# Tighter piece spacing in the second neighbour pass: a third inv/degree slot, shorter load-ahead, an earlier store and a reordered sync queue

A Trainium2 kernel in raw Bass, reviewed for correctness before it was run.

## The reference

~~~python
import numpy as np
import jax
import jax.numpy as jnp
def _softmax(x, axis=-1):
    return jax.nn.softmax(x, axis=axis)
def _gelu(x):
    return jax.nn.gelu(x, approximate=True)
def _silu(x):
    return jax.nn.silu(x)
def _sigmoid(x):
    return jax.nn.sigmoid(x)
def _layernorm(x, axis=-1, eps=1e-05):
    m = jnp.mean(x, axis=axis, keepdims=True)
    v = jnp.var(x, axis=axis, keepdims=True)
    return (x - m) / jnp.sqrt(v + eps)
def _scatter_add(tgt, idx, src, axis=0):
    return tgt.at[idx].add(src)
def _segment_sum(src, seg, n):
    return jax.ops.segment_sum(src, seg, n)
kernel_name = 'mk_gnn_resnorm_d2_gnn_r8_17d0fb'
def setup_inputs(seed: int=0):
    np.random.seed(seed)
    _w = jnp.asarray
    def _rec_inputs():
        import jax
        import jax.numpy as jnp
        _gk = jax.random.key(seed)
        x = -0.0003713 + 1 * jax.random.normal(jax.random.fold_in(_gk, 1), (12500, 128), jnp.float32)
        src = jax.random.randint(jax.random.fold_in(_gk, 2), (400000,), 0, 12500, jnp.int32)
        dst = jnp.minimum((12500 * jax.random.uniform(jax.random.fold_in(_gk, 3), (400000,)) ** 2.0).astype(jnp.int32), 99999)
        _o = jnp.argsort(dst, stable=True)
        src = src[_o]
        dst = dst[_o]
        edge_attr_64 = 0.000102155 + 1.00015 * jax.random.normal(jax.random.fold_in(_gk, 12), (400000, 64), jnp.float32)
        edge_weight = jax.random.uniform(jax.random.fold_in(_gk, 14), (400000,), jnp.float32, 0.0, 0.999999)
        return (x, src, dst, edge_attr_64, edge_weight)
    x, src, dst, edge_attr_64, edge_weight = _rec_inputs()
    def _L0_gnn_setup():
        import jax, jax.numpy as jnp
        import numpy as np
        N_NODES = 12500
        N_EDGES = 200000
        IN_FEATS = 128
        HIDDEN = 150
        NUM_OUT = 128
        def _mean_agg(h, src, dst, deg_inv):
            summed = jax.ops.segment_sum(h[src], dst, num_segments=N_NODES)
            return summed * deg_inv[:, None]
        def _sage_conv(h, src, dst, deg_inv, W_self, W_neigh, b):
            h_neigh = _mean_agg(h, src, dst, deg_inv)
            return h @ W_self + h_neigh @ W_neigh + b
        key = jax.random.key(seed)
        ks = jax.random.split(key, 9)
        x = jax.random.normal(ks[0], (N_NODES, IN_FEATS), dtype=jnp.float32)
        src = jax.random.randint(ks[1], (N_EDGES,), 0, N_NODES, dtype=jnp.int32)
        dst = jax.random.randint(ks[2], (N_EDGES,), 0, N_NODES, dtype=jnp.int32)
        def lin(k, fan_in, fan_out):
            bound = 1.0 / np.sqrt(fan_in)
            return jax.random.uniform(k, (fan_in, fan_out), jnp.float32, -bound, bound)
        W_self1 = lin(ks[3], IN_FEATS, HIDDEN)
        W_neigh1 = lin(ks[4], IN_FEATS, HIDDEN)
        b1 = jnp.zeros((HIDDEN,), jnp.float32)
        W_self2 = lin(ks[5], HIDDEN, NUM_OUT)
        W_neigh2 = lin(ks[6], HIDDEN, NUM_OUT)
        b2 = jnp.zeros((NUM_OUT,), jnp.float32)
        return {'x': x, 'src': src, 'dst': dst, 'W_self1': W_self1, 'W_neigh1': W_neigh1, 'b1': b1, 'W_self2': W_self2, 'W_neigh2': W_neigh2, 'b2': b2}
    _L0_gnn_all = _L0_gnn_setup()
    _L0_gnn_in = {k: v for k, v in _L0_gnn_all.items() if k in ('W_self1', 'W_neigh1', 'b1', 'W_self2', 'W_neigh2', 'b2')}
    del _L0_gnn_all
    def _L1_gnn_setup():
        import jax, jax.numpy as jnp
        import numpy as np
        N_NODES = 12500
        N_EDGES = 62500
        IN_CH = 128
        EDGE_CH = 64
        def _glorot(key, shape):
            fan_in, fan_out = (shape[0], shape[1])
            lim = (6.0 / (fan_in + fan_out)) ** 0.5
            return jax.random.uniform(key, shape, jnp.float32, -lim, lim)
        key = jax.random.key(seed)
        ks = jax.random.split(key, 14)
        x = jax.random.normal(ks[0], (N_NODES, IN_CH), jnp.float32)
        edge_index = jax.random.randint(ks[1], (2, N_EDGES), 0, N_NODES, jnp.int64)
        edge_attr = jax.random.normal(ks[2], (N_EDGES, EDGE_CH), jnp.float32)
        timestamps = jax.random.uniform(ks[3], (N_EDGES,), jnp.float32)
        We1 = _glorot(ks[4], (EDGE_CH, 2 * EDGE_CH))
        be1 = jnp.zeros((2 * EDGE_CH,), jnp.float32)
        We2 = _glorot(ks[5], (2 * EDGE_CH, IN_CH))
        be2 = jnp.zeros((IN_CH,), jnp.float32)
        Wt = _glorot(ks[6], (1, IN_CH))
        bt = jnp.zeros((IN_CH,), jnp.float32)
        Wn1 = _glorot(ks[7], (2 * IN_CH, IN_CH))
        bn1 = jnp.zeros((IN_CH,), jnp.float32)
        Wn2 = _glorot(ks[8], (IN_CH, IN_CH))
        bn2 = jnp.zeros((IN_CH,), jnp.float32)
        return {'x': x, 'edge_index': edge_index, 'edge_attr': edge_attr, 'timestamps': timestamps, 'We1': We1, 'be1': be1, 'We2': We2, 'be2': be2, 'Wt': Wt, 'bt': bt, 'Wn1': Wn1, 'bn1': bn1, 'Wn2': Wn2, 'bn2': bn2}
    _L1_gnn_all = _L1_gnn_setup()
    _L1_gnn_in = {k: v for k, v in _L1_gnn_all.items() if k in ('We1', 'be1', 'We2', 'be2', 'Wt', 'bt', 'Wn1', 'bn1', 'Wn2', 'bn2')}
    del _L1_gnn_all
    return {'x': x, 'src': src, 'dst': dst, 'edge_attr_64': edge_attr_64, 'edge_weight': edge_weight, 'L0_gnn_W_self1': _L0_gnn_in['W_self1'], 'L0_gnn_W_neigh1': _L0_gnn_in['W_neigh1'], 'L0_gnn_b1': _L0_gnn_in['b1'], 'L0_gnn_W_self2': _L0_gnn_in['W_self2'], 'L0_gnn_W_neigh2': _L0_gnn_in['W_neigh2'], 'L0_gnn_b2': _L0_gnn_in['b2'], 'L1_gnn_We1': _L1_gnn_in['We1'], 'L1_gnn_be1': _L1_gnn_in['be1'], 'L1_gnn_We2': _L1_gnn_in['We2'], 'L1_gnn_be2': _L1_gnn_in['be2'], 'L1_gnn_Wt': _L1_gnn_in['Wt'], 'L1_gnn_bt': _L1_gnn_in['bt'], 'L1_gnn_Wn1': _L1_gnn_in['Wn1'], 'L1_gnn_bn1': _L1_gnn_in['bn1'], 'L1_gnn_Wn2': _L1_gnn_in['Wn2'], 'L1_gnn_bn2': _L1_gnn_in['bn2']}
def reference(x, src, dst, edge_attr_64, edge_weight, L0_gnn_W_self1, L0_gnn_W_neigh1, L0_gnn_b1, L0_gnn_W_self2, L0_gnn_W_neigh2, L0_gnn_b2, L1_gnn_We1, L1_gnn_be1, L1_gnn_We2, L1_gnn_be2, L1_gnn_Wt, L1_gnn_bt, L1_gnn_Wn1, L1_gnn_bn1, L1_gnn_Wn2, L1_gnn_bn2):
    import jax
    import jax.numpy as jnp
    def _L0_gnn_ref(x, src, dst, W_self1, W_neigh1, b1, W_self2, W_neigh2, b2):
        import jax, jax.numpy as jnp
        import numpy as np
        N_NODES = 12500
        N_EDGES = 200000
        IN_FEATS = 128
        HIDDEN = 150
        NUM_OUT = 128
        def _mean_agg(h, src, dst, deg_inv):
            summed = jax.ops.segment_sum(h[src], dst, num_segments=N_NODES)
            return summed * deg_inv[:, None]
        def _sage_conv(h, src, dst, deg_inv, W_self, W_neigh, b):
            h_neigh = _mean_agg(h, src, dst, deg_inv)
            return h @ W_self + h_neigh @ W_neigh + b
        deg = jax.ops.segment_sum(jnp.ones((src.shape[0],), x.dtype), dst, num_segments=N_NODES)
        deg_inv = jnp.where(deg > 0, 1.0 / jnp.maximum(deg, 1.0), 0.0)
        h = _sage_conv(x, src, dst, deg_inv, W_self1, W_neigh1, b1)
        h = jax.nn.relu(h)
        h = _sage_conv(h, src, dst, deg_inv, W_self2, W_neigh2, b2)
        return h
    def _L1_gnn_ref(x, edge_index, edge_attr, timestamps, We1, be1, We2, be2, Wt, bt, Wn1, bn1, Wn2, bn2):
        import jax, jax.numpy as jnp
        import numpy as np
        N_NODES = 12500
        N_EDGES = 62500
        IN_CH = 128
        EDGE_CH = 64
        def _glorot(key, shape):
            fan_in, fan_out = (shape[0], shape[1])
            lim = (6.0 / (fan_in + fan_out)) ** 0.5
            return jax.random.uniform(key, shape, jnp.float32, -lim, lim)
        ts = timestamps[:, None]
        ef = jax.nn.relu(edge_attr @ We1 + be1) @ We2 + be2
        tw = jax.nn.sigmoid(ts @ Wt + bt)
        ef = ef * tw
        row, col = (edge_index[0], edge_index[1])
        combined = jnp.concatenate([x[row], ef], axis=1)
        msg = jax.nn.relu(combined @ Wn1 + bn1) @ Wn2 + bn2
        out = jax.ops.segment_sum(msg, col, num_segments=x.shape[0])
        return out + x
    edge_index = jnp.stack([src, dst])
    x = _layernorm(x + _L0_gnn_ref(x, src, dst, L0_gnn_W_self1, L0_gnn_W_neigh1, L0_gnn_b1, L0_gnn_W_self2, L0_gnn_W_neigh2, L0_gnn_b2), axis=-1)
    x = _layernorm(x + _L1_gnn_ref(x, edge_index, edge_attr_64, edge_weight, L1_gnn_We1, L1_gnn_be1, L1_gnn_We2, L1_gnn_be2, L1_gnn_Wt, L1_gnn_bt, L1_gnn_Wn1, L1_gnn_bn1, L1_gnn_Wn2, L1_gnn_bn2), axis=-1)
    return x
_drawn_inputs = setup_inputs
def setup_inputs(seed=0):
    import zlib
    import numpy as np
    out = dict(_drawn_inputs(seed))
    spreads = {'L0_gnn_b1': (0.0, 0.1),
     'L0_gnn_b2': (0.0, 0.1),
     'L1_gnn_be1': (0.0, 0.377),
     'L1_gnn_be2': (0.0, 0.1),
     'L1_gnn_bt': (0.0, 0.748),
     'L1_gnn_bn1': (0.0, 0.1),
     'L1_gnn_bn2': (0.0, 0.1)}
    factors = {'edge_weight': 8.0, 'L0_gnn_W_neigh1': 2.978, 'L1_gnn_Wt': 8.0}
    for name, (base, spread) in spreads.items():
        noise = np.random.default_rng([zlib.crc32(name.encode()), seed]).standard_normal(out[name].shape)
        drawn = base * np.exp(spread * noise) if base else spread * noise
        out[name] = jnp.asarray(drawn.astype(out[name].dtype))
    for name, factor in factors.items():
        out[name] = (out[name] * factor).astype(out[name].dtype)
    return out
~~~

## The kernel before

This version passed the check below.

Parts that the change does not touch are left out, as marked.

~~~python
from contextlib import ExitStack
from math import sqrt
import concourse.bass as bass
from concourse import mybir
FP32 = mybir.dt.float32
BF16 = mybir.dt.bfloat16
I32 = mybir.dt.int32
ALU = mybir.AluOpType
ACT = mybir.ActivationFunctionType
AX = mybir.AxisListType
ds = bass.ds
P = 128
TILES = 5
GROUP = TILES * P
UNROLL = 5
BODY = UNROLL * TILES
WIN = 64
HALF = GROUP // 2
AHEAD = 3
PARTS = 2
PIECE = PARTS * P
ROWS = 125
EPS = 1e-5
WIDEST = 5
RING = 8
SPACING = 5
PIECE_STEPS = 15
CHUNK = 7
SPLITS = 3
XCHUNKS = 3
HOTS, LOWS, BUILDS = 10, 20, 3
HOTS_SECOND, LOWS_SECOND, BUILDS_SECOND = 8, 10, 2
DEPTH_FIRST, DEPTH_SECOND, DEPTH = 10, 8, 10
EDGES_AHEAD, EDGES_RING = 4, 8
WINDOW_HOTS = 4
LOADS = 2
HIDS, GATES, GATEDS = 3, 4, 3
THIRD_STEPS = 10
SOON = 25
CARRY_MAX = 128.0
class Names:
    pass
def wait_for(eng, sem, count):
    if isinstance(count, int) and count < 1:
        return
    eng.wait_ge(sem, count)
def make_plan(m, begin, end, blocks, flat, units_by, widths, before=None):
    plan = Names()
    tiles = m.E // P
    plan.begin, plan.end, plan.tiles, plan.flat = begin, end, end - begin, flat
    plan.groups = (tiles - end) // TILES
    plan.first_group = end // TILES
    plan.his = m.PIECES * PARTS
    plan.chunks = plan.his // CHUNK
    assert plan.chunks * CHUNK == plan.his and begin % BODY == 0 and end % BODY == 0 and (tiles - end) % BODY == 0
    plan.loaded = before.blocks if before else 0
    plan.blocks = plan.loaded + blocks
    low, high = (begin / tiles) ** 2, (end / tiles) ** 2
    edges_of = [round(tiles * sqrt(low + (high - low) * b / blocks)) for b in range(blocks + 1)]
    plan.block_at = (before.block_at[:-1] if before else []) + edges_of
    assert plan.block_at[plan.loaded] == begin and plan.block_at[-1] == end
    plan.built = range(plan.loaded, plan.blocks)
    plan.units = []
    for b in plan.built:
        for tile in range(plan.block_at[b], plan.block_at[b + 1]):
            width = next(w for until, w in widths if tile < until)
            plan.units += [(tile - begin, o, min(width - o, WIDEST), b) for o in range(0, width, WIDEST)]
    plan.widest = max(o + w for _, o, w, _ in plan.units)
    plan.clear_of = P - plan.widest
    plan.unit_end = {b: sum(1 for unit in plan.units if unit[3] <= b) for b in plan.built}
    plan.sums = flat * PIECE + WIN + RING * PIECE + WIN
    def cost(unit):
        _, o, w, b = unit
        return w * plan.his * 1.75 + (1150 + 44000 / (plan.block_at[b + 1] - plan.block_at[b]) if o == 0 else 600)
    total, done, plan.slot_of = sum(cost(unit) for unit in plan.units), 0.0, []
    for unit in plan.units:
        plan.slot_of.append(int(done / total * units_by))
        done += cost(unit)
    plan.block_end = {b: plan.slot_of[plan.unit_end[b] - 1] + 2 for b in plan.built}
    plan.product_by = {}
    if before:
        ends = [4] + [plan.block_end[b] for b in plan.built]
        left = list(range(plan.loaded))
        for j, from_ in enumerate(ends):
            now = [plan.built[j - 1]] if j else []
            while left and len(now) < 2 and j < blocks:
                now.append(left.pop(0))
            length = (ends[j + 1] - from_) // len(now) - 2 if j < blocks else 7
            for i, b in enumerate(now):
                plan.product_by[b] = (from_ + i * (length + 2), length)
        assert not left
    else:
        for b in plan.built:
            from_ = plan.block_end[b]
            plan.product_by[b] = (from_, min(26, plan.block_end[b + 1] - from_ - 2) if b + 1 < plan.blocks else 9)
    plan.products = sorted(plan.product_by, key=lambda b: plan.product_by[b])
    plan.turn_of = {b: n for n, b in enumerate(plan.products)}
    plan.done_at = {b: sum(plan.product_by[b]) for b in plan.products}
    def nodes_until(tile):
        return m.N * (tile / tiles) ** 2
    ready, plan.first_block, plan.last_block = [], [], []
    for k in range(m.PIECES):
        if k < flat:
            from_ = next((b for b in range(plan.blocks) if nodes_until(plan.block_at[b]) + P >= PIECE * k - 10), plan.blocks - 1)
            plan.first_block.append(from_)
            last = next((b for b in range(plan.blocks) if nodes_until(plan.block_at[b + 1]) >= PIECE * (k + 1) + 10), plan.blocks - 1)
            plan.last_block.append(last)
            ready.append(max(plan.done_at[b] for b in range(from_, last + 1)) + 2)
        else:
            tile = tiles * sqrt(min((PIECE * (k + 1) + 80) / m.N, 1.1))
            ready.append(min(int((tile - end) / TILES) + 4, plan.groups + 2))
    plan.order, plan.start, slot = [], {}, 0
    while len(plan.order) < m.PIECES:
        k = min((k for k in range(m.PIECES) if k not in plan.start), key=lambda k: (ready[k], k))
        slot = max(slot, ready[k])
        plan.order.append(k)
        plan.start[k] = slot
        slot += SPACING
    plan.slots = plan.start[plan.order[-1]] + PIECE_STEPS
    assert [k for k in plan.order if k >= flat] == list(range(flat, m.PIECES))
    assert plan.start[flat] < min(plan.start[flat - 2], plan.start[flat - 1])
    return plan
def third_starts(m):
    starts, slot = [], 0
    for k in range(m.PIECES):
        last = min(int(m.NG * sqrt((PIECE * (k + 1) + 80) / m.N)), m.NG)
        slot = max(slot, last + 2)
        starts.append(slot)
        slot += SPACING
    return starts
def by_slot(slots, items):
    out = [[] for _ in range(slots)]
    for slot, what in items:
        out[slot].append(what)
    return out
def share(items, i, n):
    return items[len(items) * i // n:len(items) * (i + 1) // n]
def piece_place(plan, k):
    return k * PIECE if k < plan.flat else plan.flat * PIECE + WIN + (k - plan.flat) % RING * PIECE
def item(i, q, lag, total):
    while q < lag:
        i, q = i - 1, q + UNROLL
    n = i * UNROLL + q - lag
    if isinstance(n, int) and not 0 <= n < total:
        return None
    return n, i, q - lag
def place_blocks(nc, m, plan, d, t, own, later_counts, sb, sem):
    taken = [0]
    blocks = len(plan.built)
    def room(partitions, words):
        taken[0] += words
        return later_counts[0:partitions, taken[0] - words:taken[0]]
    found, worst, block_f, place_f = room(1, 8), room(1, 1), room(1, plan.blocks), room(1, plan.tiles)
    bound, place, above, off = room(1, plan.groups), room(1, plan.groups), room(1, 2 * plan.blocks), room(1, 1)
    counted_in, chain, bases_ready, checks_done = sem("tiles_in"), sem("prepare_chain"), sem("bases_ready"), sem("checks_done")
    total_summed, again_chain = sem("total_summed"), sem("again_chain")
    own_base = own.counted_base[0:1, :]
    def sync(sp):
        sp.dma_start(own.counted_base[:].bitcast(I32), d["tile_first"][plan.begin:plan.end].partition_broadcast(P)).then_inc(counted_in, 16)
    def sync_last(sp):
        sp.wait_ge(counted_in, 16)
    def vector(dve):
# ... lines 163 to 165 left out
        for b in plan.built:
            tiles = slice(plan.block_at[b] - plan.begin, plan.block_at[b + 1] - plan.begin)
            begin = own_base[:, tiles.start:tiles.start + 1]
            nc.vector.tensor_copy(block_f[:, b:b + 1], begin)
            last = nc.vector.tensor_scalar(place_f[:, tiles], own_base[:, tiles], begin, None, ALU.subtract)
        then(last)
        if plan.loaded:
# ... lines 173 to 176 left out
        nc.vector.tensor_copy(own.column[:], place_f[:]).then_inc(bases_ready, 1)
        nc.vector.tensor_scalar(above[:, 0:blocks], block_f[:, plan.loaded:], float(plan.flat * PIECE - P), None, ALU.min).then_inc(bases_ready, 1)
        dve.wait_ge(bases_ready, 2)
        nc.vector.tensor_copy(own.block_int[:], above[:, 0:blocks]).then_inc(bases_ready, 1)
        dve.wait_ge(bases_ready, 3)
        rows = t.fast_base[0:1, plan.first_group:]
        then(nc.vector.tensor_scalar(place[:], rows, float(plan.flat * PIECE), float(WIN), ALU.is_ge, ALU.mult))
        then(nc.vector.tensor_tensor(place[:], place[:], rows, ALU.add))
        wrap = plan.flat + RING
        while wrap < m.PIECES:
            then(nc.vector.tensor_scalar(bound[:], rows, float(wrap * PIECE), float(-RING * PIECE), ALU.is_ge, ALU.mult))
# ... lines 188 to 190 left out
    def vector_checks(dve, total):
        then = chained(dve, again_chain)
        then(nc.vector.tensor_scalar(found[:, 0:1], found[:, 0:1], float(plan.clear_of), None, ALU.is_gt))
        then(nc.vector.tensor_scalar(found[:, 1:2], found[:, 1:2], 0.0, None, ALU.is_lt))
        then(nc.vector.memset(above[:, 0:plan.blocks], 0.0))
# ... lines 196 to 226 left out
    def vector_again(dve, p_total):
        dve.wait_ge(total_summed, 1)
        nc.vector.tensor_scalar(own.again[:], p_total, float(plan.tiles * P), None, ALU.not_equal).then_inc(bases_ready, 1)
        dve.wait_ge(bases_ready, 5)
        if plan.loaded:
# ... lines 232 to 246 left out
def prepare(nc, m, d, t, third, dst_words, later_counts, sb, sem):
# ... lines 248 to 260 left out
    HB = m.H - P
    dst_i = dst_words[0:ROWS, 0:head_rows].bitcast(I32)
    def sync(sp):
        sp.dma_start(t.fast_base[:].bitcast(I32), d["group_first"].partition_broadcast(P)).then_inc(base_in, 16)
        sp.dma_start(t.base_int[:], d["group_first"].rearrange("(o g) -> o g", o=1)).then_inc(base_in, 16)
# ... lines 266 to 408 left out
def sum_neighbours_generally(nc, m, d, t, table, count_degrees, nodes_step, sb, pb, sem):
    C = PARTS if count_degrees else 1
# ... lines 411 to 438 left out
    def one_pass(window):
        with nc.Block() as block:
# ... lines 441 to 475 left out
            def _(pe):
                def step(i, q, _):
                    now = item(i, q, 0, m.NG)
                    if now:
                        g = now[0]
                        wait_for(pe, window_added, g - ahead)
                        pe.wait_ge(hot_ready, g + 1)
                        if count_degrees:
# ... lines 484 to 505 left out
def first_nodes(nc, m, d, t, sb, pb, sem, fast=True):
    HB = m.H - P
# ... lines 508 to 545 left out
    def store_parts(sp, n, k):
        sp.wait_ge(parts_ready, SPLITS * (n + 1))
        sp.dma_start(d["z_parts"][:, k * PARTS:(k + 1) * PARTS, :], z_parts[:, n % 2]).then_inc(parts_stored[n % 2], 16)
    def sync(sp, n, k, s):
        if s == 0:
            load(sp, n, k)
# ... lines 552 to 564 left out
    def tensor(pe, n, s):
        if s == 3:
            pe.wait_ge(xT_in, n * 16 + 16)
            wait_for(pe, z_ready, n)
            wait_for(pe, own_ready, n)
            if fast:
                wait_for(pe, z_rest_ready, 2 * n - 1)
            nc.tensor.matmul(p_hA, t.Ws1[:, 0:P], xT[:], start=True, stop=False)
# ... lines 573 to 583 left out
    def scalar(act, n, s):
        if s == 4:
            act.wait_ge(hB_set, 2 if fast else 1)
            act.wait_ge(h_summed, n + 1)
            wait_for(act, out_summed, n)
            nc.scalar.activation(hA[:], p_hA, ACT.Relu, bias=t.b1a[:, 0:1])
            nc.scalar.activation(hB[0:HB, :], p_hB, ACT.Relu, bias=t.b1b[:, 0:1]).then_inc(h_ready, 1)
        if s == 7:
            act.wait_ge(out_summed, n + 1)
            if fast:
                wait_for(act, parts_stored[n % 2], 16 * (n // 2))
                nc.scalar.copy(part(n, 0), p_out[:, :, 0, :]).then_inc(parts_ready, 1)
            wait_for(act, stored, n * 32)
            nc.scalar.copy(z[:], p_out[:, :, 0, :]).then_inc(z_ready, 1)
        if fast and s == 9:
            act.wait_ge(z_rest_ready, 2 * n + 1)
            nc.scalar.copy(part(n, 1), z_rest[:]).then_inc(parts_ready, 1)
        if fast and s == 11:
            act.wait_ge(z_rest_ready, 2 * n + 2)
            nc.scalar.copy(part(n, 2), z_rest[:]).then_inc(parts_ready, 1)
    def vector_first(dve):
        nc.vector.memset(hB[:], 1.0).then_inc(hB_set, 1)
        if fast:
            nc.vector.memset(z_parts[:, :, :, SPLITS * P:], 1.0).then_inc(hB_set, 1)
    def vector(dve, n, s, views):
        if s == 2:
            wait_for(dve, rows_stored, n * 32)
            dve.sem_inc(storing, 1)
            nc.vector.tensor_copy(degrees[:], views[1][0:1, :]).then_inc(degrees_ready, 1)
            nc.vector.tensor_scalar(inv[:], views[1], 1.0, None, ALU.max).then_inc(chain, 1)
            dve.wait_ge(chain, n * links + 1)
            nc.vector.reciprocal(inv[:], inv[:]).then_inc(chain, 1)
# ... lines 616 to 619 left out
            dve.sem_inc(mean_ready, 1)
            if fast:
                nc.vector.tensor_copy(views[2], t.zeros[:].unsqueeze(1).to_broadcast([P, PARTS, PIECE])).then_inc(chain, 1)
                dve.wait_ge(chain, n * links + 4)
        if s == 8:
            dve.wait_ge(z_ready, n + 1)
            dve.wait_ge(x_in, n * 16 + 16)
            wait_for(dve, stored, n * 32)
            nc.vector.tensor_tensor(own[:], p_out[:, :, 1, :], x[:], ALU.add).then_inc(own_ready, 1)
            if fast:
                wait_for(dve, parts_ready, SPLITS * n)
                nc.vector.tensor_tensor(z_rest[:], p_out[:, :, 0, :], part(n, 0), ALU.subtract).then_inc(z_rest_ready, 1)
        if fast and s == 10:
            dve.wait_ge(parts_ready, SPLITS * n + 2)
            nc.vector.tensor_tensor(z_rest[:], z_rest[:], part(n, 1), ALU.subtract).then_inc(z_rest_ready, 1)
    side = Names()
    side.load, side.store_rows, side.store, side.sync, side.sync_last = load, store_rows, store, sync, sync_last
    side.tensor, side.scalar, side.vector, side.vector_first = tensor, scalar, vector, vector_first
    side.ahead, side.load_ahead = 0, lambda sp, n, k: None
    side.sync_alone = sync
    return side
def second_nodes(nc, m, d, t, sb, pb, sem, fast=True):
    own, u, normed = (sb(n, [P, PARTS, P], FP32) for n in ("piece_own", "piece_u", "piece_normed"))
    slots = 2 if fast else 1
    inv, mean = sb("piece_inv", [P, slots, PIECE], FP32), sb("piece_mean", [P, PIECE], FP32)
    degrees = sb("piece_degrees", [1, slots, PIECE], FP32)
    stats, moments = sb("piece_stats", [P, PARTS, 6], FP32), sb("piece_moments", [P, PARTS, 2], FP32)
    std, scale = sb("piece_std", [P, PARTS], FP32), sb("piece_scale", [P, PARTS], FP32)
    x1T = sb("piece_x1T", [P, PIECE], FP32)
    rest, y = sb("piece_rest", [P, PARTS, P], FP32), sb("piece_y", [P, PARTS, P], FP32)
    p_flips, p_sums = (pb(n, [P, 512], FP32) for n in ("piece_p_flips", "piece_p_sums"))
    p_mean, p_x1 = p_flips[:, 0:PIECE], p_flips[:, PIECE:2 * PIECE]
    p_y, p_bias = p_sums[:, 0:PIECE], p_sums[:, PIECE:2 * PIECE]
    own_in, chain, mean_ready, mean_flipped = sem("own_in"), sem("mean_chain"), sem("mean_ready"), sem("mean_flipped")
    inv_in = [sem(f"inv_in{i}") for i in range(slots)]
    u_ready, stats_ready, aggregate_started = sem("u_ready"), sem("stats_ready"), sem("aggregate_started")
    moments_ready, std_ready, scale_ready = sem("moments_ready"), sem("std_ready"), sem("scale_ready")
    normed_ready, bias_summed, rest_ready = sem("normed_ready"), sem("bias_summed"), sem("node_rest_ready")
    x1_flipped, x1_copied, y_summed, y_ready = sem("x1_flipped"), sem("x1_copied"), sem("y_summed"), sem("y_ready")
    storing, stored = sem("storing"), sem("stored")
    links = 2 if fast else 1
    def turn(n):
        return (n % 2, n // 2) if fast else (0, n)
    def load_ahead(sp, n, k):
        i, before = turn(n)
        wait_for(sp, mean_ready, n - slots + 1)
        wait_for(sp, bias_summed, n - slots + 1)
        sp.sem_inc(storing, 1)
        sp.dma_start(inv[:, i], piece_row(d["inv"], k).partition_broadcast(P)).then_inc(inv_in[i], 16)
        sp.dma_start(degrees[:, i], piece_row(d["degree"], k).rearrange("(o n) -> o n", o=1)).then_inc(inv_in[i], 16)
    def load(sp, n, k):
        wait_for(sp, u_ready, n)
        sp.dma_start(own[:], piece_rows(d["own"], k)).then_inc(own_in, 16)
    def store(sp, n, k):
        sp.wait_ge(y_ready, n + 1)
        sp.wait_ge(rest_ready, n + 1)
        sp.sem_inc(storing, 1)
        sp.dma_start(piece_rows(d["y"], k), y[:]).then_inc(stored, 16)
        sp.dma_start(piece_rows(d["rest"], k), rest[:]).then_inc(stored, 16)
    def sync(sp, n, k, s):
        if s == 1:
            load(sp, n, k)
        if s == 11:
            store(sp, n, k)
    def sync_last(sp):
        sp.wait_ge(stored, 32 * m.PIECES)
    def tensor(pe, n, s):
        if s == 3:
            pe.wait_ge(mean_ready, n + 1)
            wait_for(pe, u_ready, n)
            wait_for(pe, x1_copied, n)
            for j in range(PARTS):
                last = nc.tensor.transpose(p_mean[:, j * P:(j + 1) * P], mean[:, j * P:(j + 1) * P], t.identity[:])
            last.then_inc(mean_flipped, 1)
        if s == 5:
            i, before = turn(n)
            pe.wait_ge(inv_in[i], before * 32 + 32)
            wait_for(pe, rest_ready, n)
            wait_for(pe, y_ready, n)
            for j in range(PARTS):
                half = slice(j * P, (j + 1) * P)
                last = nc.tensor.matmul(p_bias[:, half], degrees[:, i, half], t.bm2[0:1, :], start=True, stop=True)
            last.then_inc(bias_summed, 1)
        if s == 6:
# ... lines 704 to 724 left out
    def vector(dve, n, s, views):
        if s == 2:
            i, before = turn(n)
            dve.wait_ge(inv_in[i], before * 32 + 32)
            wait_for(dve, mean_flipped, n)
            nc.vector.tensor_tensor(mean[:], views[0], inv[:, i], ALU.mult).then_inc(chain, 1)
            dve.wait_ge(chain, n * links + 1)
            dve.sem_inc(mean_ready, 1)
            if fast:
                nc.vector.tensor_copy(views[0], t.zeros[:].to_broadcast([P, PIECE])).then_inc(chain, 1)
                dve.wait_ge(chain, n * links + 2)
# ... lines 736 to 754 left out
            wait_for(dve, rest_ready, n)
            wait_for(dve, x1_flipped, n)
            for j in range(PARTS):
                last = nc.vector.tensor_scalar(normed[:, j, :], u[:, j, :], moments[:, j, 0:1], scale[:, j:j + 1],
                                               ALU.subtract, ALU.mult)
            last.then_inc(normed_ready, 1)
        if s == 7:
            dve.wait_ge(normed_ready, n + 1)
            dve.wait_ge(bias_summed, n + 1)
            wait_for(dve, stored, n * 32)
            nc.vector.scalar_tensor_tensor(rest[:].rearrange("p j f -> p (j f)"), normed[:].rearrange("p j f -> p (j f)"),
                                           2.0, p_bias[:, 0:PIECE], ALU.mult, ALU.add).then_inc(rest_ready, 1)
        if s == 9:
            dve.wait_ge(y_summed, n + 1)
            wait_for(dve, stored, n * 32)
            nc.vector.tensor_tensor(y[:], p_y[:, 0:PIECE].rearrange("p (j f) -> p j f", f=P),
                                    t.bm1[:].unsqueeze(1).to_broadcast([P, PARTS, P]), ALU.add).then_inc(y_ready, 1)
    side = Names()
    side.load, side.store, side.sync, side.sync_last = load, store, sync, sync_last
    side.tensor, side.scalar, side.vector = tensor, scalar, vector
    side.vector_first = lambda dve: None
    side.load_ahead, side.ahead = load_ahead, 6
    def sync_alone(sp, n, k, s):
        if s == 0:
            load_ahead(sp, n, k)
        sync(sp, n, k, s)
    side.sync_alone = sync_alone
    return side
def one_hot(nc, t, hot, rel):
    return nc.vector.tensor_tensor(
        hot, t.iota_ps[:, 0:WIN].unsqueeze(1).to_broadcast([P, TILES, WIN]),
        rel.unsqueeze(2).to_broadcast([P, TILES, WIN]), ALU.is_equal)
def sum_neighbours(nc, m, plan, d, t, table, parts, first, nodes_step, sb, pb, sem):
    C = PARTS if first else 1
    wide, summed = SPLITS * P + 2, SPLITS * P + 1
    last_slot = plan.slots
    sums = sb("sums", [P, C, plan.sums], FP32)
    side = nodes_step(nc, m, d, t, sb, pb, sem)
    depth = DEPTH_FIRST if first else DEPTH_SECOND
    hots, lows, builds = (HOTS, LOWS, BUILDS) if first else (HOTS_SECOND, LOWS_SECOND, BUILDS_SECOND)
    edges = sb("edges", [P, EDGES_RING, 2, BODY], I32)
    rel = sb("rel", [P, 2, BODY], FP32)
    rows = sb("rows", [P, depth, TILES, P], FP32)
# ... lines 798 to 808 left out
    folded, sums_clear = sem("folded"), sem("sums_clear")
    steps_at = by_slot(last_slot, [(from_ + hi * length // plan.his, (b, hi))
                                   for b, (from_, length) in plan.product_by.items() for hi in range(plan.his)])
    copied_at = by_slot(last_slot, [(plan.done_at[b], b) for b in plan.products])
    flipped_at = by_slot(last_slot, [(plan.done_at[b], b) for b in plan.products])
    added_at = by_slot(last_slot, [(plan.done_at[b] + 1, b) for b in plan.products])
    pieces_at = by_slot(last_slot, [(plan.start[k] + s, (n, k, s)) for n, k in enumerate(plan.order) for s in range(PIECE_STEPS)])
    split_loads = by_slot(last_slot, [(max(from_ + c * CHUNK * length // plan.his - 2, 0), plan.turn_of[b] * plan.chunks + c)
                                      for b, (from_, length) in plan.product_by.items() for c in range(plan.chunks)])
    group_added, block_added, adds = {}, {}, 0
    for s in range(last_slot):
        if 0 <= s - 2 < plan.groups:
            adds += 1
# ... lines 822 to 854 left out
    CLEARS = 7
    clears_at = by_slot(last_slot, [(1 + n * 13, (b, z)) for n, b in enumerate(plan.built[:2]) for z in range(CLEARS)] +
                        [(plan.done_at[b] + z // 4, (b + 2, z)) for b in plan.built[:-2] for z in range(CLEARS)])
    if first:
# ... lines 859 to 866 left out
        SPLIT_FROM, SPLIT_EVERY = 7, 3
        splits_at = by_slot(last_slot, [(SPLIT_FROM + c * SPLIT_EVERY + step, (c, step)) for c in range(plan.chunks) for step in range(7)])
        assert SPLIT_FROM + plan.chunks * SPLIT_EVERY + 5 < plan.block_end[0]
    else:
# ... lines 871 to 877 left out
    with nc.Block() as block:
        @block.gpsimd
        def _(pool):
            if first:
                begin.gpsimd(pool)
            for s in range(plan.groups):
                q, body = s % UNROLL, s // UNROLL
# ... lines 885 to 888 left out
                for j in range(TILES):
                    at = q * TILES + j
                    nc.gpsimd.indirect_dma_start(
                        out=rows[:, s % depth, j, :], out_offset=None, in_=table,
                        in_offset=bass.IndirectOffsetOnAxis(ap=edges[:, body % EDGES_RING, 0, at:at + 1], axis=0)
                    ).then_inc(rows_arrived[s % depth], 16)
            for q in range(depth):
                pool.wait_ge(rows_arrived[q], len(range(q, plan.groups, depth)) * 16 * TILES)
        @block.sync
        def _(sp):
            def load_edges(body):
                wait_for(sp, sums_ready, (body - EDGES_RING + 1) * UNROLL)
                wait_for(sp, rel_ready, body - EDGES_RING + 1)
                sp.dma_start(edges[:, body % EDGES_RING], d["edges"][:, plan.end // BODY + body]).then_inc(edges_in[body % EDGES_RING], 16)
            def load_counted(chunk):
                wait_for(sp, keys_ready, key_links * (chunk - 2))
                sp.dma_start(counted[:, chunk % 3], d["edges"][:, plan.begin // BODY + chunk]).then_inc(counted_in[chunk % 3], 16)
            load_edges(0)
            if first:
                begin.sync(sp)
            placed.sync(sp)
            load_counted(0)
            for body in range(1, EDGES_AHEAD):
                load_edges(body)
            for s in range(last_slot):
# ... lines 914 to 916 left out
                    load_counted(chunk)
                if first:
                    if s == 0:
                        begin.sync_later(sp)
                    for c, step in splits_at[s]:
                        if step == 0:
                            wait_for(sp, split_ready[c % 2], SPLITS * (c // 2))
                            sp.dma_start(xs[:, c % 2], d["x"][c * CHUNK * P:(c + 1) * CHUNK * P, :].rearrange(
                                "(h p) f -> p h f", p=P)).then_inc(xs_in[c % 2], 16)
                        if step == 6:
                            sp.wait_ge(split_ready[c % 2], SPLITS * (c // 2 + 1))
                            sp.dma_start(d["x_parts"][:, c * CHUNK:(c + 1) * CHUNK, :], split[:, c % 2]).then_inc(split_stored[c % 2], 16)
                    for b in plan.built:
                        if plan.block_end[b] == s:
                            sp.wait_ge(copied, plan.unit_end[b])
                            sp.dma_start(d["counts"][b], counts_of(b)[:]).then_inc(counts_stored, 16)
                else:
                    for b in range(plan.loaded):
                        if s == (0 if b == 0 else plan.done_at[b - 1]):
                            wait_for(sp, split_used, plan.chunks * (plan.turn_of[b - 1] + 1) if b else 0)
                            sp.dma_start(counts_of(b)[:], d["counts"][b]).then_inc(counts_in, 16)
                for n in split_loads[s]:
                    if first:
                        for i in range(2):
                            sp.wait_ge(split_stored[i], 16 * plan.chunks // 2)
                    wait_for(sp, split_used, n - XCHUNKS + 1)
                    c = n % plan.chunks
                    sp.dma_start(split[:, n % XCHUNKS], parts[:, c * CHUNK:(c + 1) * CHUNK, :]).then_inc(split_in[n % XCHUNKS], 16)
                for n, k, step in pieces_at[s + side.ahead] if s + side.ahead < last_slot else []:
                    if step == 0:
                        side.load_ahead(sp, n, k)
                for n, k, step in pieces_at[s]:
                    side.sync(sp, n, k, step)
            side.sync_last(sp)
            placed.sync_last(sp)
            if first:
                begin.sync_last(sp)
                sp.wait_ge(counts_stored, 16 * plan.blocks)
        @block.tensor
        def _(pe):
            if first:
                begin.tensor(pe)
            def window_tile(g, j):
                q = g % WINDOW_HOTS
                if j == 0:
                    wait_for(pe, sums_added, group_added[g - 2] if g >= 2 else 0)
                    pe.wait_ge(hot_ready, g + 1)
                    if first:
                        pe.wait_ge(hot_summed, g + 1)
                    pe.wait_ge(rows_arrived[g % depth], (g // depth + 1) * 16 * TILES)
                last = nc.tensor.matmul(win[g % 2][:, 0:WIN], rows[:, g % depth, j, :], hot[:, q, j, :], start=j == 0, stop=j == TILES - 1)
                if j == TILES - 1:
                    if first:
                        last = nc.tensor.matmul(win[g % 2][:, WIN:2 * WIN], t.ones16[:], hot_sum[:, q, :], start=True, stop=True)
# ... lines 971 to 994 left out
            def flip_block(b):
# ... lines 996 to 1001 left out
                last.then_inc(flipped, 1)
            for s in range(last_slot):
                tiles = [(s - 1, j) for j in range(TILES)] if 0 <= s - 1 < plan.groups else []
                units = units_at[s - 1] if s else []
# ... lines 1006 to 1014 left out
                for b in flipped_at[s]:
                    flip_block(b)
                for n, k, step in pieces_at[s]:
                    if first and n == 0 and step == 3:
                        begin.tensor_pieces(pe)
                    side.tensor(pe, n, step)
            pe.wait_ge(total_added, len(plan.built))
# ... lines 1022 to 1024 left out
        def _(act):
# ... lines 1026 to 1055 left out
            if first:
                act.wait_ge(begin.zeros_ready, 1)
            nc.scalar.copy(sums[:], t.zeros[:].unsqueeze(1).to_broadcast([P, C, plan.sums])).then_inc(sums_clear, 1)
            act.wait_ge(placed.bases_ready, 4)
# ... lines 1060 to 1081 left out
        def _(dve):
# ... lines 1083 to 1124 left out
            def keys_of(chunk):
                own, ring = counted[:, chunk % 3], chunk % 2
                dve.wait_ge(counted_in[chunk % 3], 16 * (chunk // 3 + 1))
                nc.vector.tensor_tensor(node[:], own[:, 1], own_tables.counted_base[:, chunk * BODY:(chunk + 1) * BODY],
                                        ALU.subtract).then_inc(keys_ready, 1)
                nc.vector.tensor_scalar(high[:], own[:, 0], 7, None, ALU.logical_shift_right).then_inc(keys_ready, 1)
                dve.wait_ge(keys_ready, chunk * key_links + 2)
                nc.vector.scalar_tensor_tensor(key[:, ring, 0], node[:], float(plan.his), high[:], ALU.mult, ALU.add).then_inc(keys_ready, 1)
                nc.vector.scalar_tensor_tensor(low[:, ring], high[:], float(-P), own[:, 0], ALU.mult, ALU.add).then_inc(keys_ready, 1)
                dve.wait_ge(keys_ready, chunk * key_links + 4)
                if key_links == 5:
                    nc.vector.tensor_scalar(key[:, ring, 1], key[:, ring, 0], float(-WIDEST * plan.his), None, ALU.add).then_inc(keys_ready, 1)
                    dve.wait_ge(keys_ready, chunk * key_links + 5)
            def hot_unit(i):
# ... lines 1139 to 1482 left out
def sum_messages_generally(nc, m, d, t, sb, pb, sem):
# ... lines 1484 to 1626 left out
                edge_sweep(dve, step, m, 4)
    with nc.Fori(0, m.WINDOWS) as window:
        one_pass(window)
        with nc.Block() as block:
            @block.vector
            def _(dve):
                nc.vector.tensor_scalar(t.rel[:], t.rel[:], float(-WIN), None, ALU.add)
        clear_counts(nc, sems, gathered=True)
    third_pieces_alone(nc, m, side)
def gnn(nc, d):
    m = Names()
    m.N, F = d["out"].shape
    m.E = d["dst"].shape[0]
    m.H = d["Ws1"].shape[1]
    m.A = d["We1"].shape[0]
    m.NG = m.E // GROUP
    m.BODIES = m.NG // UNROLL
    m.PIECES = -(-m.N // PIECE)
    m.WINDOWS = -(-m.N // WIN)
    assert F == P and m.NG * GROUP == m.E and m.BODIES * UNROLL == m.NG and m.E % (ROWS * GROUP) == 0
    assert m.N % PIECE > P and m.PIECES * PIECE <= m.N + WIN
    first = make_plan(m, 0, 1250, 17, 9, 340, ((300, 2), (640, 3), (940, 4), (1250, 5)))
    second = make_plan(m, 1250, 1750, 16, 17, 245, ((1350, 5), (1750, 6)), first)
    m.third = third_starts(m)
    padded = m.PIECES * PIECE
    d["z"], d["own"], d["rest"], d["y"] = (nc.dram_tensor(n, [padded, P], FP32).ap() for n in ("z_d", "own_d", "rest_d", "y_d"))
    d["inv"], d["degree"] = (nc.dram_tensor(n, [padded], FP32).ap() for n in ("inv_d", "degree_d"))
    d["counts"] = nc.dram_tensor("counts_d", [first.blocks, P, first.his, P // 2], FP32).ap()
    d["x_parts"] = nc.dram_tensor("x_parts_d", [P, first.his, SPLITS * P + 2], BF16).ap()
    d["z_parts"] = nc.dram_tensor("z_parts_d", [P, first.his, SPLITS * P + 2], BF16).ap()
    with ExitStack() as whole:
        def sb(name, shape, dt):
            return whole.enter_context(nc.sbuf_tensor(name, shape, dt))
        def run(tag, build, *args):
            with ExitStack() as part:
                sems = []
                def sem(name):
                    sems.append(part.enter_context(nc.semaphore(tag + name)))
                    return sems[-1]
                build(*args, lambda n, s, dt: part.enter_context(nc.sbuf_tensor(tag + n, s, dt)),
                      lambda n, s, dt: part.enter_context(nc.psum_tensor(tag + n, s, dt)), sem)
                clear_range(nc, sems)
        def where_needed(tag, build, *args):
            again = nc.values_load(t.again[0:1, 0:1], min_val=0, max_val=1)
# ... lines 1671 to 1675 left out
        t.base_int = sb("base_int", [1, m.NG], I32)
        t.block_int = sb("block_int", [1, first.blocks], I32)
        t.again = sb("again", [1, 1], I32)
        t.identity = sb("identity", [P, P], FP32)
# ... lines 1680 to 1689 left out
        t.iota_ps = whole.enter_context(nc.psum_tensor("iota_ps", [P, 512], FP32))
        run("sum_x_", sum_neighbours, nc, m, first, d, t, d["x"], d["x_parts"], True, first_nodes)
        where_needed("any_x_", sum_neighbours_generally, nc, m, d, t, d["x"], True, first_nodes)
        run("sum_z_", sum_neighbours, nc, m, second, d, t, d["z"], d["z_parts"], False, second_nodes)
        where_needed("any_z_", sum_neighbours_generally, nc, m, d, t, d["z"], False, second_nodes)
        t.src_idx = sb("src_idx", [P, m.NG, TILES], I32)
# ... lines 1696 to 1698 left out
INPUTS = {
# ... lines 1700 to 1706 left out
def kernel(**inputs):
# ... lines 1708 to 1722 left out
    for name, short in (*INPUTS.items(), *((n, n) for n in ("dst_tiles", "xT", "edges", "tile_first", "group_first"))):
        a = np.ascontiguousarray(laid[name])
        arrays[f"in_{name}"] = a
        ap = nc.dram_tensor(f"in_{name}", a.shape, mybir.dt.from_np(a.dtype), kind="ExternalInput").ap()
        d[short] = ap
    d["out"] = nc.dram_tensor("out", list(inputs["x"].shape), FP32, kind="ExternalOutput").ap()
# ... lines 1729 to 1732 left out
~~~

## The change

The node-piece pipeline of the second pass should start a piece every 4 slots instead of 5, so that pieces held back by spacing finish sooner. To support this, `inv` and `degrees` get three rotating slots and are fetched 2 slots ahead, and the store of `y` and `rest` moves from step 11 to step 10. The sync engine now issues the piece transfers of a slot before that slot's split-chunk loads, so the `split_used` wait of those loads no longer holds back that slot's store. The first pass keeps its spacing of 5.

~~~diff
--- before.py
+++ after.py
@@ -22,9 +22,9 @@
 ROWS = 125
 EPS = 1e-5
 WIDEST = 5
 RING = 8
-SPACING = 5
+SPACING, SPACING_SECOND = 5, 4
 PIECE_STEPS = 15
 CHUNK = 7
 SPLITS = 3
 XCHUNKS = 3
@@ -43,9 +43,9 @@
 def wait_for(eng, sem, count):
     if isinstance(count, int) and count < 1:
         return
     eng.wait_ge(sem, count)
-def make_plan(m, begin, end, blocks, flat, units_by, widths, before=None):
+def make_plan(m, begin, end, blocks, flat, units_by, widths, spacing, before=None):
     plan = Names()
     tiles = m.E // P
     plan.begin, plan.end, plan.tiles, plan.flat = begin, end, end - begin, flat
     plan.groups = (tiles - end) // TILES
@@ -114,9 +114,9 @@
         k = min((k for k in range(m.PIECES) if k not in plan.start), key=lambda k: (ready[k], k))
         slot = max(slot, ready[k])
         plan.order.append(k)
         plan.start[k] = slot
-        slot += SPACING
+        slot += spacing
     plan.slots = plan.start[plan.order[-1]] + PIECE_STEPS
     assert [k for k in plan.order if k >= flat] == list(range(flat, m.PIECES))
     assert plan.start[flat] < min(plan.start[flat - 2], plan.start[flat - 1])
     return plan
@@ -639,9 +639,9 @@
     side.sync_alone = sync
     return side
 def second_nodes(nc, m, d, t, sb, pb, sem, fast=True):
     own, u, normed = (sb(n, [P, PARTS, P], FP32) for n in ("piece_own", "piece_u", "piece_normed"))
-    slots = 2 if fast else 1
+    slots = 3 if fast else 1
     inv, mean = sb("piece_inv", [P, slots, PIECE], FP32), sb("piece_mean", [P, PIECE], FP32)
     degrees = sb("piece_degrees", [1, slots, PIECE], FP32)
     stats, moments = sb("piece_stats", [P, PARTS, 6], FP32), sb("piece_moments", [P, PARTS, 2], FP32)
     std, scale = sb("piece_std", [P, PARTS], FP32), sb("piece_scale", [P, PARTS], FP32)
@@ -658,9 +658,9 @@
     x1_flipped, x1_copied, y_summed, y_ready = sem("x1_flipped"), sem("x1_copied"), sem("y_summed"), sem("y_ready")
     storing, stored = sem("storing"), sem("stored")
     links = 2 if fast else 1
     def turn(n):
-        return (n % 2, n // 2) if fast else (0, n)
+        return (n % slots, n // slots) if fast else (0, n)
     def load_ahead(sp, n, k):
         i, before = turn(n)
         wait_for(sp, mean_ready, n - slots + 1)
         wait_for(sp, bias_summed, n - slots + 1)
@@ -678,9 +678,9 @@
         sp.dma_start(piece_rows(d["rest"], k), rest[:]).then_inc(stored, 16)
     def sync(sp, n, k, s):
         if s == 1:
             load(sp, n, k)
-        if s == 11:
+        if s == 10:
             store(sp, n, k)
     def sync_last(sp):
         sp.wait_ge(stored, 32 * m.PIECES)
     def tensor(pe, n, s):
@@ -772,9 +772,9 @@
     side = Names()
     side.load, side.store, side.sync, side.sync_last = load, store, sync, sync_last
     side.tensor, side.scalar, side.vector = tensor, scalar, vector
     side.vector_first = lambda dve: None
-    side.load_ahead, side.ahead = load_ahead, 6
+    side.load_ahead, side.ahead = load_ahead, 2
     def sync_alone(sp, n, k, s):
         if s == 0:
             load_ahead(sp, n, k)
         sync(sp, n, k, s)
@@ -934,20 +934,20 @@
                     for b in range(plan.loaded):
                         if s == (0 if b == 0 else plan.done_at[b - 1]):
                             wait_for(sp, split_used, plan.chunks * (plan.turn_of[b - 1] + 1) if b else 0)
                             sp.dma_start(counts_of(b)[:], d["counts"][b]).then_inc(counts_in, 16)
+                for n, k, step in pieces_at[s + side.ahead] if s + side.ahead < last_slot else []:
+                    if step == 0:
+                        side.load_ahead(sp, n, k)
+                for n, k, step in pieces_at[s]:
+                    side.sync(sp, n, k, step)
                 for n in split_loads[s]:
                     if first:
                         for i in range(2):
                             sp.wait_ge(split_stored[i], 16 * plan.chunks // 2)
                     wait_for(sp, split_used, n - XCHUNKS + 1)
                     c = n % plan.chunks
                     sp.dma_start(split[:, n % XCHUNKS], parts[:, c * CHUNK:(c + 1) * CHUNK, :]).then_inc(split_in[n % XCHUNKS], 16)
-                for n, k, step in pieces_at[s + side.ahead] if s + side.ahead < last_slot else []:
-                    if step == 0:
-                        side.load_ahead(sp, n, k)
-                for n, k, step in pieces_at[s]:
-                    side.sync(sp, n, k, step)
             side.sync_last(sp)
             placed.sync_last(sp)
             if first:
                 begin.sync_last(sp)
@@ -1644,10 +1644,10 @@
     m.PIECES = -(-m.N // PIECE)
     m.WINDOWS = -(-m.N // WIN)
     assert F == P and m.NG * GROUP == m.E and m.BODIES * UNROLL == m.NG and m.E % (ROWS * GROUP) == 0
     assert m.N % PIECE > P and m.PIECES * PIECE <= m.N + WIN
-    first = make_plan(m, 0, 1250, 17, 9, 340, ((300, 2), (640, 3), (940, 4), (1250, 5)))
-    second = make_plan(m, 1250, 1750, 16, 17, 245, ((1350, 5), (1750, 6)), first)
+    first = make_plan(m, 0, 1250, 17, 9, 340, ((300, 2), (640, 3), (940, 4), (1250, 5)), SPACING)
+    second = make_plan(m, 1250, 1750, 16, 17, 245, ((1350, 5), (1750, 6)), SPACING_SECOND, first)
     m.third = third_starts(m)
     padded = m.PIECES * PIECE
     d["z"], d["own"], d["rest"], d["y"] = (nc.dram_tensor(n, [padded, P], FP32).ap() for n in ("z_d", "own_d", "rest_d", "y_d"))
     d["inv"], d["degree"] = (nc.dram_tensor(n, [padded], FP32).ap() for n in ("inv_d", "degree_d"))
~~~

## The check

The check is the build for the chip, then a run in the instruction-level simulator with its race detector on. The run must end, and the outputs must be finite and agree with the reference within bounds. The ways it can end:

A. it passes
B. a data race: two accesses to the same memory (SBUF, PSUM or DRAM) that nothing orders, a PSUM bank conflict among them
C. a semaphore race: a wait that different increments can meet, or an increment or clear that is not ordered with a wait and can change what the wait sees
D. deadlock or hang: instructions wait on each other for ever, whether the build finds the cycle, the simulator stops, or the run times out
E. NaN or inf turns up in an output or on the way
F. wrong values: finite, but they differ from the reference by more than the check allows
G. a read of memory that was never written or still holds another tile's data, or an access out of bounds
H. the build refuses the kernel: no space, an operand or instruction that the hardware rules do not allow, or a check of the builder such as low-precision accumulation
I. the chip stops the program with an error

## The review, before the run

**Plan.** The greedy order picks `min(... key=(ready[k], k))`, which does not depend on spacing. The order of the 49 pieces is therefore unchanged, and each start is the same or earlier but never before `ready`. Piece 17 is ready at int((1913.8-1750)/5)+4 = 36, while pieces 15 and 16 wait for the last block near slot 255, so the asserts hold. `plan.slots` stays above 277+14, past the last group add (slot 276) and the last product (about 253), so no `by_slot` index overflows. Ring places are read and zeroed no later than before, so reuse by piece k+8 is safer. The new positional argument matches both calls.

**inv and degrees, three slots.** `load_ahead(n)` waits for `mean_ready` and `bias_summed` at n-2, so both readers of piece n-3 have finished. Each slot has its own `inv_in[i]`, raised by 32 per load, and the waits use `before * 32 + 32` with `before = n // slots`. A later load into the slot cannot raise it before both waits have passed. The general path keeps `(0, n)` with one slot. The load comes 4 slots before its first use in step 2.

**Engine orders that swap at spacing 4.** These deserve the most suspicion.
- Tensor: step 3 of n+1 now precedes step 8 of n. It waits for `x1_copied` n+1, made by ScalarE's step 7 of n in the same slot, which needs only earlier slots. `p_mean` and `p_x1` share a bank, and the `u_ready` and `x1_copied` waits still keep writer and readers apart. The Trainium skill's PSUM page makes any two engines on one bank and quadrant a collision, so these waits matter.
- Tensor step 5 of n+1 falls in the slot of step 9 of n and waits for `y_ready` n+1. Vector step 9 needs `y_summed` from the slot before and an older store, so there is no cycle. The `rest_ready` and `y_ready` waits protect the `p_sums` bank.
- Vector: step 2 of n+1 now precedes step 7 of n. They share no buffer, and `mean` is guarded by `mean_flipped`.
- Vector: `y` of n (step 9) still precedes the step-5 work of n+1, which falls in the same slot. `u`'s old reader, `normed`, was waited for in step 7 of n, two slots earlier.

**Stores.** Step 7 of n waits for `stored` at n*32. The store of n-1 is issued at start(n-1)+10, at most start(n)+6, one slot before; step 11 would have put it in the same slot. Store n cannot be issued before `y_ready` n+1, so its increments cannot satisfy the earlier wait.

**Sync order.** With two products in one block interval, their length is about 5 slots for 14 chunks. A split load in slot s may then wait for tensor slot s+2, which can need vector slot s+1, whose step 7 can need the store of sync slot s. That store is now issued before the split load, so the chain closes. The store itself waits only on vector slot s-1, whose split chunks were loaded by slot s-3. `own` loads come 4 slots before their likely use and wait for `u_ready`.

The first pass also gets the new sync order. Its split loads keep their `split_stored` waits and their two-slot lead, and nothing visible in its piece transfers depends on the same slot's split load.

**Space.** `inv` grows by 1 KiB per partition and `degrees` by another 1 KiB, since a one-partition tensor still reserves the bytes everywhere. One semaphore is added. The second pass already uses smaller `HOTS_SECOND`, `LOWS_SECOND` and `DEPTH_SECOND`, so SBUF may be tight, and the omitted allocations prevent an exact sum.

**Numerics.** The arithmetic and layouts are unchanged.

**Least trusted place.** The unseen step 6 and step 8 tensor waits and the step 5 and 6 vector waits, which must be explicit rather than implied by the old order. The old tail past the last group already ran without help from window waits and passed.

A 73%, B 8%, C 2%, D 6%, E 0.5%, F 2.5%, G 1%, H 6.5%, I 0.5%.

Forecast: A.

## The result

The version passed the check. It also gave the right result on a Trainium2 chip.

## An earlier try

An earlier version of this change deadlocked:

~~~text
DeadlockException: Deadlock detected!
simulate(): machine quiescent with 7 timeline(s) still parked — deadlock:
  core 0 I-109560: parked on SemWait { wait: SyncWait { sync_type: semaphore, id: 166, ant_name: Some("sum_z_built"), wait_mode: sem_ge_imm, wait_value: Some(175), wait_reg: None }, receive_overhead_ns: 11 }
  core 0 I-179419: parked on SemWait { wait: SyncWait { sync_type: semaphore, id: 166, ant_name: Some("sum_z_built"), wait_mode: sem_ge_imm, wait_value: Some(174), wait_reg: None }, receive_overhead_ns: 4 }
  core 0 I-74708: parked on SemWait { wait: SyncWait { sync_type: semaphore, id: 185, ant_name: Some("sum_z_sums_ready"), wait_mode: sem_ge_imm, wait_value: Some(58), wait_reg: None }, receive_overhead_ns: 8 }
  core 0 I-78633: parked on SemWait { wait: SyncWait { sync_type: semaphore, id: 231, ant_name: Some("sum_z_bias_summed"), wait_mode: sem_ge_imm, wait_value: Some(4), wait_reg: None }, receive_overhead_ns: 0 }
  core 0 I-82180: parked on DeviceAcquire { device: Engine { engine: PE, component: WAIT_STAGE }, role: OTHER, parts: DeviceParts { mask: 65535, mode: 0 } }
[cut]
~~~

From that version to this one:

~~~diff
--- before.py
+++ after.py
@@ -634,38 +634,38 @@
             nc.vector.tensor_tensor(z_rest[:], z_rest[:], part(n, 1), ALU.subtract).then_inc(z_rest_ready, 1)
     side = Names()
     side.load, side.store_rows, side.store, side.sync, side.sync_last = load, store_rows, store, sync, sync_last
     side.tensor, side.scalar, side.vector, side.vector_first = tensor, scalar, vector, vector_first
     side.ahead, side.load_ahead = 0, lambda sp, n, k: None
     side.sync_alone = sync
     return side
 def second_nodes(nc, m, d, t, sb, pb, sem, fast=True):
     own, u, normed = (sb(n, [P, PARTS, P], FP32) for n in ("piece_own", "piece_u", "piece_normed"))
-    slots = 2 if fast else 1
+    slots = 3 if fast else 1
     inv, mean = sb("piece_inv", [P, slots, PIECE], FP32), sb("piece_mean", [P, PIECE], FP32)
     degrees = sb("piece_degrees", [1, slots, PIECE], FP32)
     stats, moments = sb("piece_stats", [P, PARTS, 6], FP32), sb("piece_moments", [P, PARTS, 2], FP32)
     std, scale = sb("piece_std", [P, PARTS], FP32), sb("piece_scale", [P, PARTS], FP32)
     x1T = sb("piece_x1T", [P, PIECE], FP32)
     rest, y = sb("piece_rest", [P, PARTS, P], FP32), sb("piece_y", [P, PARTS, P], FP32)
     p_flips, p_sums = (pb(n, [P, 512], FP32) for n in ("piece_p_flips", "piece_p_sums"))
     p_mean, p_x1 = p_flips[:, 0:PIECE], p_flips[:, PIECE:2 * PIECE]
     p_y, p_bias = p_sums[:, 0:PIECE], p_sums[:, PIECE:2 * PIECE]
     own_in, chain, mean_ready, mean_flipped = sem("own_in"), sem("mean_chain"), sem("mean_ready"), sem("mean_flipped")
     inv_in = [sem(f"inv_in{i}") for i in range(slots)]
     u_ready, stats_ready, aggregate_started = sem("u_ready"), sem("stats_ready"), sem("aggregate_started")
     moments_ready, std_ready, scale_ready = sem("moments_ready"), sem("std_ready"), sem("scale_ready")
     normed_ready, bias_summed, rest_ready = sem("normed_ready"), sem("bias_summed"), sem("node_rest_ready")
     x1_flipped, x1_copied, y_summed, y_ready = sem("x1_flipped"), sem("x1_copied"), sem("y_summed"), sem("y_ready")
     storing, stored = sem("storing"), sem("stored")
     links = 2 if fast else 1
     def turn(n):
-        return (n % 2, n // 2) if fast else (0, n)
+        return (n % slots, n // slots) if fast else (0, n)
     def load_ahead(sp, n, k):
         i, before = turn(n)
         wait_for(sp, mean_ready, n - slots + 1)
         wait_for(sp, bias_summed, n - slots + 1)
         sp.sem_inc(storing, 1)
         sp.dma_start(inv[:, i], piece_row(d["inv"], k).partition_broadcast(P)).then_inc(inv_in[i], 16)
         sp.dma_start(degrees[:, i], piece_row(d["degree"], k).rearrange("(o n) -> o n", o=1)).then_inc(inv_in[i], 16)
     def load(sp, n, k):
         wait_for(sp, u_ready, n)
@@ -673,19 +673,19 @@
     def store(sp, n, k):
         sp.wait_ge(y_ready, n + 1)
         sp.wait_ge(rest_ready, n + 1)
         sp.sem_inc(storing, 1)
         sp.dma_start(piece_rows(d["y"], k), y[:]).then_inc(stored, 16)
         sp.dma_start(piece_rows(d["rest"], k), rest[:]).then_inc(stored, 16)
     def sync(sp, n, k, s):
         if s == 1:
             load(sp, n, k)
-        if s == 11:
+        if s == 10:
             store(sp, n, k)
     def sync_last(sp):
         sp.wait_ge(stored, 32 * m.PIECES)
     def tensor(pe, n, s):
         if s == 3:
             pe.wait_ge(mean_ready, n + 1)
             wait_for(pe, u_ready, n)
             wait_for(pe, x1_copied, n)
             for j in range(PARTS):
@@ -767,19 +767,19 @@
         if s == 9:
             dve.wait_ge(y_summed, n + 1)
             wait_for(dve, stored, n * 32)
             nc.vector.tensor_tensor(y[:], p_y[:, 0:PIECE].rearrange("p (j f) -> p j f", f=P),
                                     t.bm1[:].unsqueeze(1).to_broadcast([P, PARTS, P]), ALU.add).then_inc(y_ready, 1)
     side = Names()
     side.load, side.store, side.sync, side.sync_last = load, store, sync, sync_last
     side.tensor, side.scalar, side.vector = tensor, scalar, vector
     side.vector_first = lambda dve: None
-    side.load_ahead, side.ahead = load_ahead, 6
+    side.load_ahead, side.ahead = load_ahead, 2
     def sync_alone(sp, n, k, s):
         if s == 0:
             load_ahead(sp, n, k)
         sync(sp, n, k, s)
     side.sync_alone = sync_alone
     return side
 def one_hot(nc, t, hot, rel):
     return nc.vector.tensor_tensor(
         hot, t.iota_ps[:, 0:WIN].unsqueeze(1).to_broadcast([P, TILES, WIN]),
@@ -929,30 +929,30 @@
                     for b in plan.built:
                         if plan.block_end[b] == s:
                             sp.wait_ge(copied, plan.unit_end[b])
                             sp.dma_start(d["counts"][b], counts_of(b)[:]).then_inc(counts_stored, 16)
                 else:
                     for b in range(plan.loaded):
                         if s == (0 if b == 0 else plan.done_at[b - 1]):
                             wait_for(sp, split_used, plan.chunks * (plan.turn_of[b - 1] + 1) if b else 0)
                             sp.dma_start(counts_of(b)[:], d["counts"][b]).then_inc(counts_in, 16)
+                for n, k, step in pieces_at[s + side.ahead] if s + side.ahead < last_slot else []:
+                    if step == 0:
+                        side.load_ahead(sp, n, k)
+                for n, k, step in pieces_at[s]:
+                    side.sync(sp, n, k, step)
                 for n in split_loads[s]:
                     if first:
                         for i in range(2):
                             sp.wait_ge(split_stored[i], 16 * plan.chunks // 2)
                     wait_for(sp, split_used, n - XCHUNKS + 1)
                     c = n % plan.chunks
                     sp.dma_start(split[:, n % XCHUNKS], parts[:, c * CHUNK:(c + 1) * CHUNK, :]).then_inc(split_in[n % XCHUNKS], 16)
-                for n, k, step in pieces_at[s + side.ahead] if s + side.ahead < last_slot else []:
-                    if step == 0:
-                        side.load_ahead(sp, n, k)
-                for n, k, step in pieces_at[s]:
-                    side.sync(sp, n, k, step)
             side.sync_last(sp)
             placed.sync_last(sp)
             if first:
                 begin.sync_last(sp)
                 sp.wait_ge(counts_stored, 16 * plan.blocks)
         @block.tensor
         def _(pe):
             if first:
                 begin.tensor(pe)
~~~

## Which parts matter

Each of these was run through the same check:

- the change without its part at lines 643 to 662 (from `slots = 2 if fast else 1`) of the kernel before: passed the check

## Why

**What the runs decide.** The full change passed, and the result on the chip was right. An earlier version also used spacing 4, but kept two `inv` slots, `side.ahead` at 6, the store at step 11 and the split loads first; it deadlocked. The full change without the third slot and its `turn` line passed as well. So the third slot is not what this check needs. The shorter `ahead`, the earlier store and the new sync order are enough without it; no run separates those three, and none tries the third slot without them.

**Load-ahead on the sync queue.** In code order, the sync engine reaches `wait_for(sp, bias_summed, n - slots + 1)` in slot start(n) - `ahead`. The tensor engine raises that semaphore in step 5 with `last.then_inc(bias_summed, 1)`.
- Earlier try, two slots, `ahead` 6, pieces packed 4 apart: sync waits in slot start(n-2)+2 for tensor slot start(n-2)+5, three slots in its future. The split loads and edge loads of the slots between stand behind that wait.
- Spacing 5, the kernel before: start(n-2)+4 against +5, one slot ahead. A chunk is loaded about two slots before its use, which covers that.
- Part left out, `ahead` 2, two slots: start(n-2)+6, one slot after the event.
- This version, three slots: start(n-3)+10 against start(n-3)+5, five slots after it.

The tool parks one instruction on `sum_z_bias_summed` at 4. Among the printed lines that value fits `load_ahead` of n = 5 (5 - 2 + 1) or vector step 7 of n = 3. Either way the tensor engine had not finished step 5 of the fourth piece. The message names no engine there, and no printed line of it can be tied to the wait at the head of the tensor queue. The three-slot lead is therefore a strong candidate for the cycle, not a proven one.

**Store against split load.** Vector step 7 of n waits for `stored` at `n * 32`, so the store of n-1 must already be issued. At step 10 with spacing 4 it goes out no later than sync slot start(n)+6, one slot earlier.

A split load waits for `split_used` at `n - XCHUNKS + 1`. For a product length of 5, chunk 5 is loaded in slot from-1. It waits for chunk 2, whose last step falls in tensor slot from+1, two slots on. If that tensor slot needs the next vector slot, the store must stand before the split load within its sync slot; now it does. With the store still at step 11, the split load one slot earlier could block it even in the new order. Those two mixtures were not run.

**Reuse of `inv` and `degrees`.** The load into `n % slots` waits until the readers of n - `slots` are counted on `mean_ready` and `bias_summed`. Each slot has its own `inv_in[i]`, raised by 32 per load and awaited at `before * 32 + 32`. Two small slips, neither run:
- `turn` left at `n % 2` with three slots would write piece n over piece n-2 while waiting only for n-3.
- A wait of `n - slots` would let the load of n = 3 go with no wait at all.

**PSUM banks and `plan.start`.** `p_flips` and `p_sums` keep the explicit waits on `u_ready`, `x1_copied`, `rest_ready` and `y_ready`. Some tensor, scalar and vector steps are left out above; for those the passing race detector is the evidence. The order of pieces does not depend on spacing, because the key is `(ready[k], k)`.

**Not settled.** Which of the three remaining parts is necessary, whether `sum_neighbours_generally` was ever entered, and how much time is saved.

## On a chip

The output on a Trainium2 chip was right, so correctness there is shown for that run only; no timing is shown. On the chip it matters that `p_flips` and `p_sums` are kept apart, since the Trainium skill's PSUM page says two engines on one bank and quadrant at once raise an error instead of being arbitrated. That they are kept apart rests on the explicit waits in the code and on the passing race detector.

## The review in hindsight

The forecast was right. The steps that carried it are the "Sync order" and "Stores" paragraphs: the first counted a split load waiting two tensor slots ahead and put the store before it in the same sync slot, and the second used step 10 to place the store one slot before vector step 7.

There is one real gap. On `load_ahead` the review says it "waits for `mean_ready` and `bias_summed` at n-2, so both readers of piece n-3 have finished" and "The load comes 4 slots before its first use in step 2." That checks reuse and lateness, but not what the wait does to the sync queue behind it. Comparing start(n) - `ahead` with the tensor slot of step 5 would have shown that `ahead` = 6 with two slots puts sync three slots in front at spacing 4, and that the new values put it five slots behind. The parked wait in the earlier try fits this spot.

The same count would have shown that the third slot adds margin but is not required for this wait at `ahead` = 2; the run without it passed. The 6% on a deadlock was reasonable given the hidden steps.

## What to carry to other kernels

When the spacing of a software pipeline shrinks, take each wait on a shared in-order queue and compare the slot that issues it with the slot in which its event is produced. A prefetch issued too early can block the queue behind it: here two slots, the early prefetch, the old store step and the old order together hung at spacing 4. Place work that others are waiting for ahead of work that waits on the future, and then run with single parts left out, since a part that looks essential (the third slot) may be only margin.
